# A change to a kernel

A Trainium2 kernel in raw Bass. Each change is traced through the code before it is run; then its result is given, and at the end why.

## The inputs

From the reference program:

~~~python
kernel_name = 'mk_cond_resid_d2_seqx_r8_5d1e61'
~~~

The reference program's inputs, by name, type and shape:

~~~text
x: float32 [32, 32, 512]
itok_Bx16_0_63: int32 [32, 16]
itok_B_207_1644: int32 [32]
itok_B_0_7: int32 [32]
L0_cond_Wq: float32 [4096, 512]
L0_cond_Wk: float32 [1024, 512]
L0_cond_Wv: float32 [1024, 512]
L0_cond_Wo: float32 [512, 4096]
L0_cond_q_norm_w: float32 [128]
L0_cond_k_norm_w: float32 [128]
L0_cond_k_cache: float32 [64, 32, 8, 128]
L0_cond_v_cache: float32 [64, 32, 8, 128]
L1_cond_W: float32 [512, 512]
L1_cond_Wr: float32 [8, 512]
L1_cond_A: float32 [8, 16, 512]
L1_cond_B: float32 [8, 512, 16]
~~~

## The kernel

This version passes the check below. Parts that the changes do not touch are left out, as marked.

~~~python
from contextlib import ExitStack
import concourse.bass as bass
from concourse import mybir
ALU = mybir.AluOpType
ACT = mybir.ActivationFunctionType
AX = mybir.AxisListType
F32 = mybir.dt.float32
F32R = mybir.dt.float32r
I32 = mybir.dt.int32
BF16 = mybir.dt.bfloat16
P = 128
BATCH, SEQ, HID = 32, 32, 512
D, HQ, HK = 128, 32, 8
PAGES, PSIZE, NPP = 64, 32, 16
L = NPP * PSIZE
REP = HQ // HK
GK = 2
GROUPS = HK // GK
TILES = BATCH * SEQ // P
ROWS = P // SEQ
PAIRS = ROWS * GK
KC = HID // P
LC = L // P
PPC = P // PSIZE
KEYS = L + SEQ
SLOTS = 4
HALVES = 10
PARTS = GROUPS * HALVES + 4
NBLK = 3
GQ = GK * REP
TOKENS_CACHED = PAGES * PSIZE
SCALE = 1.0 / float(D) ** 0.5
EPS = 1e-6
BIG = 1e30
# ... lines 35 to 49 left out
def program(nc, xT, x, kv, wqkv, wo, block_table, seqlens, lang, qw, kw, inv_freq, w1T, aT, bT, out, y_dram):
    mask_dram = nc.dram_tensor("mask_rows", (BATCH, KEYS), BF16, kind="Internal").ap()
    ctx = ExitStack()
    with ctx:
        sb = lambda n, s, d=F32: ctx.enter_context(nc.sbuf_tensor(n, s, d))
        pb = lambda n, s: ctx.enter_context(nc.psum_tensor(n, s, F32))
        sem = lambda n: ctx.enter_context(nc.semaphore(n))
        w_hi = sb("w_hi", [P, NBLK, KC, 512], F32R)
        w_lo = sb("w_lo", [P, NBLK, KC, 512], F32R)
# ... lines 59 to 61 left out
        x_raw = sb("x_raw", [P, KC, P])
        x_hi = sb("x_hi", [P, KC, P], F32R)
        x_lo = sb("x_lo", [P, KC, P], F32R)
        raw = sb("raw", [P, 512])
        rope_u = sb("rope_u", [P, 512])
        rope_v = sb("rope_v", [P, 512])
        squares = sb("squares", [P, 512], BF16)
# ... lines 69 to 75 stand in the diff
        qT_hi = sb("qT_hi", [P, GK, ROWS, REP, SEQ], F32R)
        qT_lo = sb("qT_lo", [P, GK, ROWS, REP, SEQ], F32R)
        kv_rows = sb("kv_rows", [P, ROWS, LC, 2 * GK * D])
        kT = sb("kT", [P, SLOTS, 2, KEYS], F32R)
        k_new = sb("k_new", [P, ROWS, GK, 2, SEQ], F32R)
        soft = sb("soft", [P, 2 * KEYS + 2 * (L + P)])
        scores = soft[:, 0:2 * KEYS].rearrange("p (a n) -> p a n", a=2)
        probs = soft[:, 2 * KEYS:].rearrange("p (a n) -> p a n", a=2)
# ... lines 84 to 86 left out
        pT = sb("pT", [P, L + P])
        oT_hi = sb("oT_hi", [P, GQ, P], F32R)
        oT_lo = sb("oT_lo", [P, GQ, P], F32R)
        mask = sb("mask", [P, ROWS, KEYS], BF16)
        y_tile = sb("y_tile", [P, HID])
        ident = sb("ident", [P, P])
        cos = sb("cos", [P, TILES, D // 2])
        sin = sb("sin", [P, TILES, D // 2])
        table = sb("table", [P, 4, D])
        norm_w = sb("norm_w", [P, 2, D])
        warm = sb("warm", [P, 1])
        minus_half = sb("minus_half", [P, REP])
        half_pi = sb("half_pi", [P, 1])
        row_i = sb("row_i", [BATCH, 1], I32)
        row_f = sb("row_f", [BATCH, 1])
# ... lines 102 to 104 left out
        row_base = sb("row_base", [P, BATCH * LC])
        step_idx = sb("step_idx", [P, ROWS * LC], I32)
        expert = sb("expert", [P, E_])
        SX = pb("SX", [P, 1024])
        PT = pb("PT", [P, 1024])
        O = pb("O", [P, 512])
# ... lines 111 to 117 stand in the diff
                 "kT_done kT_hi_ready kT_ready mask_made mask_stored mask0_in mask1_in "
                 "s_done min_ready exp_done rden_ready probs_ready "
                 "pT_done pT_ready pv_done o_hi_ready o_ready y_done "
                 "l1_turned l1_thi l1_tlo l1_h l1_hcopy l1_g l1_e l1_gh l1_ghT l1_ghThi l1_ghTlo "
                 "l1_base l1_sum l1_out trig_w step_idx_ready base_ready warm").split()
        sm = {n: sem(n) for n in names}
        kv_in = [sem(f"kv{b}_in") for b in range(ROWS)]
        l1_y_in = [sem(f"l1_y{b}_in") for b in range(ROWS)]
        freq = y_tile[:, 288:288 + D // 2]
        seq_i = y_tile.bitcast(I32)[:, 352:352 + BATCH]
        lang_i = y_tile.bitcast(I32)[:, 384:384 + BATCH]
# ... lines 129 to 133 left out
        pair_gt = rope_u[:, :].rearrange("p (t e f) -> p t e f", t=TILES, e=E_)
        pair_eq = rope_v[:, :].rearrange("p (t e f) -> p t e f", t=TILES, e=E_)
# ... lines 136 to 150 left out
        wide = [SX[:, 0:512], SX[:, 512:1024], PT[:, 0:512], PT[:, 512:1024], O[:, :], KT[:, :]]
        narrow = [PROJ, MISC]
        y_turned = lambda t: lambda c: (wo_hi[:, t, c * P:(c + 1) * P], wo_lo[:, t, c * P:(c + 1) * P])
        SX_AT = 512 - 9 * SEQ
# ... lines 155 to 161 stand in the diff
        L1_LO_AT = ((6, 2), (6, 3), (6, 6), (6, 7))
        WO_FIRST = 2 * NBLK
        def half_parts(m):
            if m < WO_FIRST:
# ... lines 166 to 185 left out
        key_index = rope_v[:, :]
        BLOCK_AT = (1, 3, 5)
        L1_SUB = 10
        def next_tile(g, t):
            return (g + 1, 0) if isinstance(t, int) and t == TILES - 1 else (g, t + 1)
        def table_parts(t):
            c, s = ((a[:, t, :] if isinstance(t, int) else a[:, bass.ds(t, 1), :].rearrange("p a n -> p (a n)"))
# ... lines 193 to 201 left out
        def _(sp):
# ... lines 203 to 207 left out
            def load_half(g, m):
                src = (wqkv[bass.ds(g * NBLK + m // 2, 1), :, :] if m < WO_FIRST
# ... lines 210 to 217 left out
            def load_l1(m):
                sp.wait_ge(sm["w_lo_ready"], GROUPS * HALVES + m - 1)
                if m < 2:
                    dst, src = stage[:, m, :, :], w1T.rearrange("p (c n) -> p c n", c=KC)[:, 2 * m:2 * m + 2, :]
                else:
                    dst, src = l1_stage(m), aT.rearrange("p (c n) -> p c n", c=KC) if m == 2 else bT[:, :]
                sp.dma_start(dst, src).then_inc(sm["stage1_in" if m % 2 else "stage0_in"], 16)
            def load_x(i, tn):
                sp.wait_ge(sm["x_ready"], i)
                sp.nop(nofuse=True)
                sp.dma_start(x_raw[:, :, :], xT[bass.ds(tn, 1), :, :].rearrange("a p n -> p (a n)")
                             .rearrange("p (c n) -> p c n", c=KC)).then_inc(sm["xT_in"], 16)
            def load_mask(i, t, half):
# ... lines 231 to 233 left out
                sp.dma_start(mask[:, 2 * half:2 * half + 2, :].rearrange("p b n -> p (b n)"),
                             rows.to_broadcast([P, 2 * KEYS])).then_inc(sm["mask1_in" if half else "mask0_in"], 16)
            sp.dma_start(pages_i, block_table.to_broadcast([P, BATCH * NPP])).then_inc(sm["bt_in"], 16)
            sp.dma_start(x_raw[:, :, :], xT[0, :, :].rearrange("p (c n) -> p c n", c=KC)).then_inc(sm["xT_in"], 16)
# ... lines 238 to 240 left out
            sp.wait_ge(sm["mask_made"], 1)
            sp.dma_start(mask_dram[:, :], y_tile.bitcast(BF16)[0:BATCH, 0:KEYS]).then_inc(sm["mask_stored"], 16)
# ... lines 243 to 246 left out
            for half in range(2):
                sp.dma_start(mask[:, 2 * half:2 * half + 2, :].rearrange("p b n -> p (b n)"),
                             mask_dram[2 * half:2 * half + 2, :].rearrange("(a b) n -> a (b n)", a=1)
                             .to_broadcast([P, 2 * KEYS])).then_inc(sm["mask1_in" if half else "mask0_in"], 16)
            sp.wait_ge(sm["x_ready"], 1)
            sp.dma_start(x_raw[:, :, :], xT[1, :, :].rearrange("p (c n) -> p c n", c=KC)).then_inc(sm["xT_in"], 16)
# ... lines 253 to 255 left out
            sp.wait_ge(sm["trig"], 2 + ROWS)
            def body(g, t, final):
                i = g * TILES + t
                fixed = isinstance(t, int)
                last = final and fixed and t == TILES - 1
# ... lines 261 to 268 left out
                sp.dma_start(y_tile[:, :], y_rows[bass.ds(t, 1), :, :].rearrange("a p n -> p (a n)")
# ... lines 270 to 273 left out
                if not last:
# ... lines 275 to 284 left out
                if not last:
# ... lines 286 to 295 left out
                if last:
                    for b in range(ROWS):
                        n = 1 if b == ROWS - 1 else 2
# ... lines 299 to 304 left out
                sp.dma_start(y_rows[bass.ds(t, 1), :, :].rearrange("a p n -> p (a n)"), y_tile[:, :]
# ... lines 306 to 308 left out
            for t in range(TILES):
                sp.wait_ge(sm["l1_sum"], t + 1)
                sp.dma_start(out_rows[t, :, :], y_all[:, t, :]).then_inc(sm["l1_out"], 16)
            sp.wait_ge(sm["l1_out"], 16 * TILES)
# ... lines 313 to 325 stand in the diff
                mm = three_pass(PROJ[:, :], xs, lambda c: (w_hi[:, k, c, :], w_lo[:, k, c, :]), n, first, KC - 1)
                if first + n == KC:
                    mm.then_inc(sm["proj_done"], 1)
            def turn_keys(i, p):
                b, h = p // GK, p % GK
                n = i * PAIRS + p
                if h == 0:
                    pe.wait_ge(kv_in[b], (i + 1) * 16 * LC)
                if not (isinstance(n, int) and n == 0):
                    pe.wait_ge(sm["kT_ready"], n)
# ... lines 336 to 352 stand in the diff
            def score(i, p):
                b, h = p // GK, p % GK
                n = i * PAIRS + p
                if p < GK:
# ... lines 357 to 366 left out
            def turn_probs(i, p):
                b = p // GK
                pe.wait_ge(sm["probs_ready"], i * PAIRS + p + 1)
                for c in range(LC):
                    nc.tensor.transpose(PT[:, c * P:(c + 1) * P], probs[:, p % 2, c * P:(c + 1) * P], ident[:, :])
                nc.tensor.transpose(PT[:, L:L + P], probs[:, p % 2, new_rows(b)], ident[:, :]
                                    ).then_inc(sm["pT_done"], 1)
            def weigh(i, p):
                b, h = p // GK, p % GK
                pe.wait_ge(sm["pT_ready"], i * PAIRS + p + 1)
                pe.wait_ge(sm["o_ready"], CREDIT + i * PAIRS + p)
                if p == 0:
                    pe.wait_ge(sm["v_own_ready"], i + 1)
                cols = slice(h * D, (h + 1) * D)
                for c in range(LC):
                    nc.tensor.matmul(O[:, 0:P], kv_rows[:, b, c, GK * D + h * D:GK * D + (h + 1) * D], pT[:, c * P:(c + 1) * P],
                                     start=c == 0, stop=False)
                nc.tensor.matmul(O[:, 0:P], v_own[:, b, cols], pT[:, L:L + P], start=False, stop=True
                                 ).then_inc(sm["pv_done"], 1)
            def project_out(i, h, part, wcount):
                first, n = part
                if h == 0 and first == 0:
                    pe.wait_ge(sm["y_added"], CREDIT + i)
                pe.wait_ge(sm["w_lo_ready"], wcount + 2 * h)
                pe.wait_ge(sm["o_ready"], CREDIT + i * PAIRS + PAIRS - GK + h + 1)
                mm = three_pass(MISC[:, :], lambda c: (oT_hi[:, c, :], oT_lo[:, c, :]),
                                lambda c: (wo_hi[:, c, :], wo_lo[:, c, :]), n, h * REP + first, GQ - 1)
                if h == GK - 1 and first + n == REP:
                    mm.then_inc(sm["y_done"], 1)
            pe.wait_ge(sm["ident_ready"], 2)
# ... lines 397 to 409 stand in the diff
            turn_q(0, 1)
            score(0, 1)
            def body(g, t, final):
                i = g * TILES + t
                fixed = isinstance(t, int)
                end_of_group = fixed and t == TILES - 1
                last = final and end_of_group
                wcount = g * HALVES + (HALVES if end_of_group else 0)
                fill = [[(0, c) for c in range(KC)], [(1, 0), (1, 1)], [(1, 2), (1, 3)],
                        [(2, 0), (2, 1)], [(2, 2), (2, 3)], [], [], []]
                for p in range(PAIRS):
                    turn_probs(i, p)
                    if p + 3 < PAIRS:
                        turn_keys(i, p + 3)
                    elif not last:
                        turn_keys(i + 1, p + 3 - PAIRS)
                    if p == PAIRS - 1:
                        project_out(i, 0, (0, REP // 2), g * HALVES + WO_FIRST + 2)
                    if p + 2 < PAIRS:
                        score(i, p + 2)
                    elif not last:
# ... lines 431 to 444 stand in the diff
            def turn_y(t):
                for c in range(KC):
                    tr = nc.tensor.transpose(wide[t % 6][:, c * P:(c + 1) * P], y_all[:, t, c * P:(c + 1) * P], ident[:, :])
                tr.then_inc(sm["l1_turned"], 1)
# ... lines 449 to 459 left out
            def turn_gh(t):
# ... lines 461 to 463 left out
                nc.tensor.transpose(narrow[t % 2][:, 0:P], gh[:, t, :], ident[:, :]).then_inc(sm["l1_ghT"], 1)
            def up(t):
                pe.wait_ge(sm["l1_ghTlo"], t + 1)
                ah, al = x_hi[:, t % 4, :], x_lo[:, t % 4, :]
# ... lines 468 to 499 left out
        def _(act):
            act.dma_start(seq_i[:, :], seqlens.to_broadcast([P, BATCH])).then_inc(sm["pos_in"], 16)
            act.dma_start(freq[:, :], inv_freq.to_broadcast([P, D // 2])).then_inc(sm["pos_in"], 16)
            act.dma_start(row_i[:, :], seqlens.rearrange("a b -> b a")).then_inc(sm["row_in"], 16)
            act.dma_start(norm_w[:, 0, :], qw.to_broadcast([P, D])).then_inc(sm["consts_in"], 16)
            act.dma_start(norm_w[:, 1, :], kw.to_broadcast([P, D])).then_inc(sm["consts_in"], 16)
            act.dma_start(lang_i[:, :], lang.to_broadcast([P, BATCH])).then_inc(sm["lang_in"], 16)
            def sines():
                act.wait_ge(sm["trig"], 2)
                nc.scalar.activation(cos[:, :, :], cos[:, :, :], ACT.Sin, bias=half_pi[:, 0:1], scale=-1.0
                                     ).then_inc(sm["const_ready"], 1)
                nc.scalar.activation(sin[:, :, :], sin[:, :, :], ACT.Sin).then_inc(sm["const_ready"], 1)
            def take_block(i, k):
                act.wait_ge(sm["sq_ready"], i * NBLK + k)
                act.wait_ge(sm["proj_done"], i * NBLK + k + 1)
                act.wait_ge(sm["uv_ready"], i * NBLK + k)
                if k == 0:
                    nc.scalar.activation(raw[:, 0:GK * D], PROJ[:, 0:GK * D], ACT.Copy)
                    act.wait_ge(sm["v_own_ready"], i)
                    nc.scalar.activation(v_next[:, :], PROJ[:, GK * D:512], ACT.Copy).then_inc(sm["raw_ready"], 1)
                else:
                    nc.scalar.activation(raw[:, :], PROJ[:, :], ACT.Copy).then_inc(sm["raw_ready"], 1)
            def square_block(i, k):
                act.wait_ge(sm["raw_ready"], i * NBLK + k + 1)
                act.wait_ge(sm["ms_ready"], i * NBLK + k)
                n = GK if k == 0 else REP
                for r in range(n):
                    sq = nc.scalar.activation(squares[:, r * D:(r + 1) * D], raw[:, r * D:(r + 1) * D], ACT.Square,
                                              accum_out=sumsq[:, k, r:r + 1])
                sq.then_inc(sm["sq_ready"], 1)
            def keep_v(i):
                act.wait_ge(sm["raw_ready"], i * NBLK + 1)
                act.wait_ge(sm["pv_done"], CREDIT + i * PAIRS)
                act.nop(nofuse=True)
                for b in range(ROWS):
                    rows = slice(b * SEQ, (b + 1) * SEQ)
                    kept = nc.scalar.activation(v_own[rows, b, :], v_next[rows, :], ACT.Copy)
                kept.then_inc(sm["v_own_ready"], 1)
            def take_kT(i, p):
                act.wait_ge(sm["kT_done"], i * PAIRS + p + 1)
                nc.scalar.activation(kT[:, p % SLOTS, 0, 0:L], KT[:, :], ACT.Copy).then_inc(sm["kT_hi_ready"], 1)
            def take_kT_new(i):
                act.wait_ge(sm["kT_new_done"], i + 1)
                act.wait_ge(sm["slots_ready"], 2 * i)
                nc.scalar.activation(k_new[:, :, :, 0, :].rearrange("p b h s -> p h b s"),
                                     K_NEW.rearrange("p (h b s) -> p h b s", h=GK, b=ROWS), ACT.Copy
                                     ).then_inc(sm["kT_new_hi_ready"], 1)
            def take_qT(i, h):
                act.wait_ge(sm["q_turned"], i * GK + h + 1)
                src = PROJ if h else MISC
                nc.scalar.activation(qT_hi[:, h, :, :, :].rearrange("p b r s -> p r b s"),
                                     src[:, :].rearrange("p (r b s) -> p r b s", r=REP, b=ROWS), ACT.Copy
                                     ).then_inc(sm["qT_hi_ready"], 1)
            def take_pT(i, p):
                act.wait_ge(sm["pT_done"], i * PAIRS + p + 1)
                nc.scalar.activation(pT[:, :], PT[:, 0:L + P], ACT.Copy).then_inc(sm["pT_ready"], 1)
            def exponent(i, p):
                act.wait_ge(sm["min_ready"], CREDIT + i * PAIRS + p + 1)
                nc.scalar.activation(probs[:, p % 2, 0:KEYS], scores[:, p % 2, :], ACT.Exp, bias=min_all[:, p:p + 1],
                                     scale=-1.0, accum_out=den[:, p:p + 1]).then_inc(sm["exp_done"], 1)
            def round_half(n, m, hi, src):
                act.wait_ge(sm["stage1_in" if m % 2 else "stage0_in"], (n // 2 + m // 2 + 1) * 16)
                nc.scalar.activation(hi, src, ACT.Copy).then_inc(sm["w_hi_ready"], 1)
            def round_weights(g, t, p, final):
                for m in range(HALVES):
# ... lines 565 to 570 left out
                    else:
                        act.wait_ge(sm["proj_done"], (g + 1) * TILES * NBLK - NBLK + m // 2 + 1)
                    round_half(group * HALVES, m, half_parts(m)[0], stage[:, m % 2, :, :])
                for m in range(4):
                    if final and (t, p) == L1_HI_AT[m]:
                        act.wait_ge(sm["proj_done"], GROUPS * TILES * NBLK - NBLK + max(m - 1, 0) + 1)
                        round_half(GROUPS * HALVES, m, l1_parts(m)[0], l1_stage(m))
            act.wait_ge(sm["setup"], 1)
            nc.scalar.activation(warm[:, :], half_pi[:, 0:1], ACT.Sin).then_inc(sm["warm"], 1)
            def startup_block(k, in_count, src):
                for half in range(2):
                    c = 2 * half
# ... lines 583 to 588 stand in the diff
            startup_block(1, 0, lambda half: w1_stage[:, 2 * half:2 * half + 2, :])
            act.wait_ge(sm["warm"], 1)
# ... lines 591 to 603 stand in the diff
            take_kT(0, 2)
            act.dma_start(y_dram[:, :], x[:, :]).then_inc(sm["y_init"], 16)
            take_qT(0, 1)
            act.wait_ge(sm["v_zero"], 1)
            keep_v(0)
            exponent(0, 1)
            def body(g, t, final):
# ... lines 611 to 630 stand in the diff
                    if not last and p == PAIRS - 1:
                        keep_v(i + 1)
                    if isinstance(t, int):
                        round_weights(g, t, p, final)
            walk(act, body)
            def take_h(t):
                act.wait_ge(sm["l1_h"], t + 1)
                nc.scalar.activation(h_all[:, t, :], narrow[t % 2][:, 0:ER + E_], ACT.Copy).then_inc(sm["l1_hcopy"], 1)
            for t in range(TILES):
# ... lines 640 to 642 left out
                nc.scalar.activation(wo_hi[:, t, :], wide[t % 6], ACT.Copy).then_inc(sm["l1_thi"], 1)
# ... lines 644 to 649 left out
            for t in range(TILES):
                act.wait_ge(sm["l1_ghT"], t + 1)
                nc.scalar.activation(x_hi[:, t % 4, :], narrow[t % 2][:, 0:P], ACT.Copy).then_inc(sm["l1_ghThi"], 1)
        @block.vector
        def _(dve):
            V = nc.vector
            count = [0]
            def setup(ins):
                count[0] += 1
                ins.then_inc(sm["setup"], 1)
                dve.wait_ge(sm["setup"], count[0])
# ... lines 661 to 674 left out
                        rest_half(GROUPS * HALVES, m, lo, hi, l1_stage(m))
            def startup_rest(k, src):
                for half in range(2):
                    c = 2 * half
# ... lines 679 to 686 stand in the diff
            def rotate(i, k):
                dve.wait_ge(sm["raw_ready"], i * NBLK + k + 1)
                dve.wait_ge(sm["sum_ready"], i * NBLK + k)
                dve.wait_ge(sm["rot_ready"], i * NBLK + k)
                dve.wait_ge(sm["table_ready"], (i + 1) * 8)
                n, tc = (GK, 2) if k == 0 else (REP, 0)
                w = n * D
                V.tensor_tensor(rope_u[:, 0:w].rearrange("p (r d) -> p r d", d=D), raw[:, 0:w].rearrange("p (r d) -> p r d", d=D),
                                table[:, tc:tc + 1, :].to_broadcast([P, n, D]), ALU.mult)
                r4 = lambda a: a[:, 0:w].rearrange("p (r f d) -> p r f d", r=n, f=2)
                V.scalar_tensor_tensor(r4(rope_v)[:, :, 0, :], r4(raw)[:, :, 1, :], -1.0,
                                       table[:, tc + 1:tc + 2, 0:64].to_broadcast([P, n, 64]), ALU.mult, ALU.mult)
                V.tensor_tensor(r4(rope_v)[:, :, 1, :], r4(raw)[:, :, 0, :],
                                table[:, tc + 1:tc + 2, 64:128].to_broadcast([P, n, 64]), ALU.mult
                                ).then_inc(sm["uv_ready"], 1)
            def mean_square(i, k):
                n = GK if k == 0 else REP
                dve.wait_ge(sm["sq_ready"], i * NBLK + k + 1)
                V.tensor_scalar(meansq[:, k, 0:n], sumsq[:, k, 0:n], 1.0 / D, EPS, ALU.mult, ALU.add
                                ).then_inc(sm["ms_ready"], 1)
            def minimum(i, p):
# ... lines 708 to 710 left out
                if not (isinstance(n, int) and n < 2):
# ... lines 712 to 715 left out
                V.tensor_tensor_reduce(scores[:, p % 2, :], SX[:, SX_AT:SX_AT + KEYS], mask[:, b, :], 1.0, BIG,
                                       ALU.add, ALU.min, min_all[:, p:p + 1]).then_inc(sm["min_ready"], 1)
            def normalise(i, p):
# ... lines 719 to 721 left out
                V.tensor_scalar(probs[:, p % 2, 0:KEYS], probs[:, p % 2, 0:KEYS], rden[:, p:p + 1], None, ALU.mult
                                ).then_inc(sm["probs_ready"], 1)
            def take_o(i, p):
                b, h = p // GK, p % GK
                dve.wait_ge(sm["pv_done"], CREDIT + i * PAIRS + p + 1)
                src = O[:, 0:P].rearrange("p (r s) -> p r s", r=REP)
                hi = oT_hi[:, h * REP:(h + 1) * REP, b * SEQ:(b + 1) * SEQ]
                lo = oT_lo[:, h * REP:(h + 1) * REP, b * SEQ:(b + 1) * SEQ]
# ... lines 730 to 732 left out
            def rest_kT(i, p):
                dve.wait_ge(sm["kT_hi_ready"], i * PAIRS + p + 1)
                V.tensor_tensor(kT[:, p % SLOTS, 1, 0:L], KT[:, :], kT[:, p % SLOTS, 0, 0:L].bitcast(F32), ALU.subtract
                                ).then_inc(sm["kT_ready"], 1)
            def rest_kT_new(i):
                dve.wait_ge(sm["kT_new_hi_ready"], i + 1)
                V.tensor_tensor(k_new[:, :, :, 1, :].rearrange("p b h s -> p h b s"),
                                K_NEW.rearrange("p (h b s) -> p h b s", h=GK, b=ROWS),
                                k_new[:, :, :, 0, :].rearrange("p b h s -> p h b s").bitcast(F32), ALU.subtract
                                ).then_inc(sm["kT_new_ready"], 1)
            def fill_slots(i, half):
                dve.wait_ge(sm["kT_new_ready"], i + 1)
                n = i * PAIRS + half * SLOTS
                if not (isinstance(n, int) and n == 0):
                    dve.wait_ge(sm["s_done"], n)
                V.tensor_copy(kT[:, :, :, L:KEYS],
                              k_new[:, 2 * half:2 * half + 2, :, :, :].rearrange("p b h z s -> p (b h) z s")
                              ).then_inc(sm["slots_ready"], 1)
            def rest_qT(i, h):
                dve.wait_ge(sm["qT_hi_ready"], i * GK + h + 1)
                turned = lambda q: q[:, h, :, :, :].rearrange("p b r s -> p r b s")
                src = PROJ if h else MISC
                V.tensor_tensor(turned(qT_lo), src[:, :].rearrange("p (r b s) -> p r b s", r=REP, b=ROWS),
                                turned(qT_hi).bitcast(F32), ALU.subtract).then_inc(sm["qT_ready"], 1)
            def add_y(i, dst):
                dve.wait_ge(sm["y_done"], CREDIT + i + 1)
                dve.wait_ge(sm["y_in"], (i + 1) * 16)
                V.tensor_tensor(dst, y_tile[:, :], MISC[:, :], ALU.add).then_inc(sm["y_added"], 1)
            setup(V.memset(half_pi[:, :], 1.5707963267948966))
            setup(V.memset(minus_half[:, :], -0.5))
            per_row = lambda a, j: a[j * SEQ:(j + 1) * SEQ, :].rearrange("p (t j) -> p t j", j=ROWS)[:, :, j]
            dve.wait_ge(sm["pos_in"], 32)
            dve.wait_ge(sm["iota_ready"], ROWS)
            for j in range(ROWS):
                setup(V.tensor_copy(pos[j * SEQ:(j + 1) * SEQ, :], per_row(seq_i, j)))
            setup(V.tensor_scalar(pos[:, :], pos[:, :], in_page[:, 0:1], None, ALU.add))
            half_d = D // 2
            ang, turns = (a[:, :].rearrange("p (t n) -> p t n", t=TILES) for a in (rope_u, raw))
            setup(V.tensor_tensor(ang, pos[:, :].rearrange("p (t a) -> p t a", a=1).to_broadcast([P, TILES, half_d]),
                                  freq[:, :].rearrange("p (a n) -> p a n", a=1).to_broadcast([P, TILES, half_d]), ALU.mult))
            setup(V.tensor_scalar(turns, ang, 0.15915494309189535, MAGIC, ALU.mult, ALU.add))
            setup(V.tensor_scalar(turns, turns, -MAGIC, None, ALU.add))
            setup(V.scalar_tensor_tensor(sin[:, :, :], turns, -TWO_PI_1, ang, ALU.mult, ALU.add))
            setup(V.scalar_tensor_tensor(sin[:, :, :], turns, -TWO_PI_2, sin[:, :, :], ALU.mult, ALU.add))
            setup(V.scalar_tensor_tensor(sin[:, :, :], turns, -TWO_PI_3, sin[:, :, :], ALU.mult, ALU.add))
            V.tensor_scalar(sin[:, :, :], sin[:, :, :], -PI_LOW, PI_LOW, ALU.max, ALU.min).then_inc(sm["trig"], 1)
            dve.wait_ge(sm["trig"], 1)
# ... lines 780 to 792 stand in the diff
            dve.wait_ge(sm["const_ready"], 2)
            first_table = table_parts(0)
            for dst, a, w in first_table:
                V.tensor_tensor(dst, a, w, ALU.mult).then_inc(sm["table_ready"], 1)
            startup_rest(1, lambda half: w1_stage[:, 2 * half:2 * half + 2, :])
            dve.wait_ge(sm["trig"], 2)
# ... lines 799 to 812 stand in the diff
            rotate(0, 2)
            normalise(0, 0)
            mean_square(0, 2)
            rest_kT(0, 2)
            split_x(1)
            dve.wait_ge(sm["lang_in"], 16)
            for j in range(ROWS):
                V.tensor_copy(lang_t[j * SEQ:(j + 1) * SEQ, :], per_row(lang_i, j)).then_inc(sm["trig"], 1)
            rest_qT(0, 1)
            minimum(0, 1)
            def body(g, t, final):
                i = g * TILES + t
# ... lines 825 to 830 stand in the diff
                        normalise(i + 1, 0)
                    if p + 2 < PAIRS:
                        minimum(i, p + 2)
                    elif not last:
# ... lines 835 to 837 left out
                    if p + 3 < PAIRS:
                        rest_kT(i, p + 3)
                    elif not last:
                        rest_kT(i + 1, p + 3 - PAIRS)
                    if not last:
                        if p in (1, 2, 4):
# ... lines 844 to 855 stand in the diff
                if not (final and fixed and t >= TILES - 2):
                    split_x(i + 2)
                add_y(i, y_all[:, TILES - 1, :] if last else y_tile[:, :])
            walk(dve, body)
# ... lines 860 to 872 left out
            gating(V.tensor_tensor(gate, ex.rearrange("p (a e) -> p a e", a=1).to_broadcast(te),
                                   lang_t[:, :].rearrange("p (t a) -> p t a", a=1).to_broadcast(te), ALU.is_equal))
            gating(V.scalar_tensor_tensor(lg, gate, 5.0, h_all[:, :, ER:ER + E_], ALU.mult, ALU.add))
            gating(V.tensor_tensor(lower, ex.rearrange("p (a f) -> p a f", a=1).to_broadcast([P, E_, E_]),
                                   ex.rearrange("p (e a) -> p e a", a=1).to_broadcast([P, E_, E_]), ALU.is_lt))
            other = lg.rearrange("p t (a f) -> p t a f", a=1).to_broadcast(tee)
            own = lg.rearrange("p t (e a) -> p t e a", a=1).to_broadcast(tee)
            gating(V.tensor_tensor(pair_gt, other, own, ALU.is_gt))
            gating(V.tensor_tensor(pair_eq, other, own, ALU.is_equal))
            gating(V.tensor_tensor(pair_eq, pair_eq, lower.rearrange("p (a e) f -> p a e f", a=1).to_broadcast(tee), ALU.mult))
            gating(V.tensor_tensor(pair_gt, pair_gt, pair_eq, ALU.add))
            gating(V.tensor_reduce(rank, pair_gt, AX.X, ALU.add))
            gating(V.tensor_reduce(top, lg, AX.X, ALU.max))
            gating(V.tensor_tensor(lg, lg, top.rearrange("p (t a) -> p t a", a=1).to_broadcast(te), ALU.subtract))
            assert gs[0] == L1_SUB
            dve.wait_ge(sm["l1_e"], 1)
            gating(V.scalar_tensor_tensor(gate, rank, 1.5, expo, ALU.is_lt, ALU.mult))
            gating(V.tensor_reduce(total, gate, AX.X, ALU.add))
            gating(V.reciprocal(total, total))
            gating(V.tensor_scalar(total, total, 2.0, None, ALU.mult))
            gating(V.tensor_tensor(gate, gate, total.rearrange("p (t a) -> p t a", a=1).to_broadcast(te), ALU.mult))
            for t in range(TILES):
                V.tensor_tensor(gh[:, t, :].rearrange("p (e r) -> p e r", e=E_),
                                h_all[:, t, 0:ER].rearrange("p (e r) -> p e r", e=E_),
                                gate[:, t, :].rearrange("p (e a) -> p e a", a=1).to_broadcast([P, E_, R_]), ALU.mult
                                ).then_inc(sm["l1_gh"], 1)
            def rest_ghT(t):
                dve.wait_ge(sm["l1_ghThi"], t + 1)
                V.tensor_tensor(x_lo[:, t % 4, :], narrow[t % 2][:, 0:P], x_hi[:, t % 4, :].bitcast(F32), ALU.subtract
# ... lines 902 to 904 left out
            for t in range(TILES):
                dve.wait_ge(sm["l1_base"], t + 1)
                V.tensor_tensor(y_all[:, t, :], wide[t % 6], y_all[:, t, :], ALU.add).then_inc(sm["l1_sum"], 1)
# ... lines 908 to 910 left out
        def _(pool):
            G = nc.gpsimd
            G.memset(ident[:, :], 0.0).then_inc(sm["ident_ready"], 1)
            pool.wait_ge(sm["ident_ready"], 1)
            G.affine_select(out=ident[:, :], in_=ident[:, :], compare_op=ALU.not_equal, fill=1.0, base=0,
                            pattern=[[-1, P]], channel_multiplier=1).then_inc(sm["ident_ready"], 1)
            for j in range(ROWS):
                if j > 0:
                    pool.wait_ge(sm["iota_ready"], j)
                G.iota(in_page[j * SEQ:(j + 1) * SEQ, :], [[0, 1]], base=0, channel_multiplier=1,
                       allow_small_or_imprecise_dtypes=True).then_inc(sm["iota_ready"], 1)
            pool.wait_ge(sm["iota_ready"], ROWS)
            G.iota(key_index, [[1, L]], base=0, channel_multiplier=0, allow_small_or_imprecise_dtypes=True
                   ).then_inc(sm["iota_ready"], 1)
            pool.wait_ge(sm["iota_ready"], ROWS + 1)
            G.iota(expert[:, :], [[1, E_]], base=0, channel_multiplier=0, allow_small_or_imprecise_dtypes=True
                   ).then_inc(sm["iota_ready"], 1)
            def gather(b, first, n):
                for c in range(first, first + n):
                    G.indirect_dma_start(kv_rows[:, b, c, :], None, kv[:, :],
                                         bass.IndirectOffsetOnAxis(ap=step_idx[:, b * LC + c:b * LC + c + 1], axis=0)
                                         ).then_inc(kv_in[b], 16)
            def take_indices(t, nth):
                pool.nop(nofuse=True)
                G.tensor_copy(step_idx[:, :], row_base[:, bass.ds(t * (ROWS * LC), ROWS * LC)]
                              ).then_inc(sm["step_idx_ready"], 1)
                pool.wait_ge(sm["step_idx_ready"], nth)
                pool.nop(nofuse=True)
            def make_table(i, tn):
# ... lines 940 to 945 stand in the diff
                pool.wait_ge(sm["uv_ready"], nth)
# ... lines 947 to 962 stand in the diff
            pool.wait_ge(sm["bt_in"], 16)
            G.tensor_copy(pages_f, pages_i).then_inc(sm["idx_ready"], 1)
            pool.wait_ge(sm["idx_ready"], 1)
            for j in range(PPC):
                q = slice(j * PSIZE, (j + 1) * PSIZE)
                G.tensor_scalar(row_base[q, :], pages_f[q, :].rearrange("p (a j) -> p a j", j=PPC)[:, :, j],
                                float(PSIZE), in_page[q, 0:1], ALU.mult, ALU.add).then_inc(sm["idx_ready"], 1)
# ... lines 970 to 978 stand in the diff
            pool.wait_ge(sm["const_ready"], 2)
            make_table(1, 1)
            def body(g, t, final):
                i = g * TILES + t
                fixed = isinstance(t, int)
                last = final and fixed and t == TILES - 1
# ... lines 985 to 989 left out
                b = ROWS - 1
# ... lines 991 to 993 left out
                if last:
                    return
                rotate_sum(i + 1, 0)
                if fixed and t == TILES - 1:
                    G.tensor_scalar(row_base[:, :], row_base[:, :], float(TOKENS_CACHED), 0.0, ALU.add, ALU.add
                                    ).then_inc(sm["base_ready"], 1)
                    pool.wait_ge(sm["base_ready"], g + 1)
                for row in range(ROWS):
# ... lines 1002 to 1004 left out
                rotate_sum(i + 1, 1)
                next_values(1)
                rotate_sum(i + 1, 2)
# ... lines 1008 to 1011 left out
def kernel(x, itok_Bx16_0_63, itok_B_207_1644, itok_B_0_7, L0_cond_Wq, L0_cond_Wk, L0_cond_Wv, L0_cond_Wo,
# ... lines 1013 to 1018 left out
    x2 = np.asarray(x).reshape(BATCH * SEQ, HID)
    xT = x2.reshape(TILES, P, KC, P).transpose(0, 3, 2, 1).reshape(TILES, P, KC * P)
    k4 = np.asarray(L0_cond_k_cache).reshape(TOKENS_CACHED, GROUPS, GK * D)
    v4 = np.asarray(L0_cond_v_cache).reshape(TOKENS_CACHED, GROUPS, GK * D)
    kv = np.concatenate([k4, v4], axis=2).transpose(1, 0, 2).reshape(GROUPS * TOKENS_CACHED, 2 * GK * D)
    wq, wk, wv, wo = (np.asarray(a) for a in (L0_cond_Wq, L0_cond_Wk, L0_cond_Wv, L0_cond_Wo))
    blocks = []
    for g in range(GROUPS):
        n = GK * D
        blocks.append(chunked(np.concatenate([wk[g * n:(g + 1) * n], wv[g * n:(g + 1) * n]], axis=0).T))
        for h in range(GK):
            r = (g * GK + h) * REP * D
            blocks.append(chunked(wq[r:r + REP * D].T))
    wo_l = wo.T.reshape(GROUPS * 2, REP, D, HID).transpose(0, 2, 1, 3).reshape(GROUPS * 2, D, REP * HID)
# ... lines 1033 to 1053 left out
~~~

## The check

Each version is built for the chip and then run in the instruction-level simulator with its race detector on. The run must end, and the outputs must be finite and agree with the reference within bounds. A version can fail by a data race, a semaphore race, a deadlock, NaN or inf, wrong values, a read of memory that it has not written, or a refusal by the build. The simulator fills memory that was never written with NaN and refuses most reads of bytes that still belong to an earlier tile. The race detector takes semaphore waits and drains, with what follows from them, as order. Queue order serves between TensorE's matmuls and transposes, except in the row-tile case below; on another engine it does not order a compute instruction's write after an earlier compute instruction's read, whatever the distance. It also counts as data races, when nothing orders them, two engines on one PSUM bank and 32-partition quadrant, reads included; two matmuls from different row tiles of one tiling mode into one bank and quadrant; and two Pool instructions in which different Q7 cores both read or both write the same 16 partitions, the cores being counted from each operand's start partition. A wait on an engine's compute instruction covers its earlier compute instructions. Most reads of SBUF or PSUM bytes last written under another tensor's name are refused, padding included.

## Change 1, to the kernel above

~~~diff
--- before.py
+++ after.py
@@ -69,7 +69,7 @@
         sumsq = sb("sumsq", [P, NBLK, REP])
         meansq = sb("meansq", [P, NBLK, REP])
         rstd = sb("rstd", [P, REP])
-        q_rot = sb("q_rot", [P, 512])
+        q_rot = sb("q_rot", [P, GK, 512])
         k_rot = sb("k_rot", [P, GK * D])
         v_next = sb("v_next", [P, GK * D])
         v_own = sb("v_own", [P, ROWS, GK * D])
@@ -111,7 +111,7 @@
         KT = pb("KT", [P, 512])
         PROJ = pb("PROJ", [P, 512])
         MISC = pb("MISC", [P, 512])
-        names = ("pos_in row_in consts_in lang_in bt_in ident_ready iota_ready setup trig const_ready idx_ready v_zero "
+        names = ("pos_in row_in row_ready consts_in lang_in bt_in ident_ready iota_ready setup trig const_ready idx_ready v_zero "
                  "stage0_in stage1_in w1_in w_hi_ready w_lo_ready xT_in x_hi_ready x_ready y_init y_in y_added y_stored "
                  "proj_done raw_ready sq_ready ms_ready pow_ready uv_ready sum_ready rot_ready table_ready "
                  "kT_new_done kT_new_hi_ready kT_new_ready slots_ready q_turned qT_hi_ready qT_ready v_own_ready "
@@ -155,7 +155,7 @@
         score_parts = ((0, 9 * SEQ), (9 * SEQ, KEYS))
         def new_rows(b):
             return slice(L - b * SEQ, L - b * SEQ + P)
-        K_NEW = PROJ[:, 0:GK * P]
+        K_NEW = MISC[:, 0:GK * P]
         HI_AT = ((6, 1), (6, 2), (6, 4), (6, 6), (7, 0), (7, 2), (0, 0), (0, 1), (0, 4), (0, 5))
         LO_AT = ((6, 2), (6, 3), (6, 5), (6, 7), (7, 1), (7, 3), (0, 1), (0, 2), (0, 5), (0, 6))
         L1_HI_AT = ((6, 1), (6, 2), (6, 5), (6, 6))
@@ -313,13 +313,11 @@
         @block.tensor
         def _(pe):
             xs = lambda c: (x_hi[:, c, :], x_lo[:, c, :])
-            def proj(i, k, part, wcount, new_keys_first=False):
+            def proj(i, k, part, wcount):
                 first, n = part
                 if first == 0:
                     if k == 0:
                         pe.wait_ge(sm["x_ready"], i + 1)
-                    if k == NBLK - 1 and new_keys_first:
-                        pe.wait_ge(sm["kT_new_ready"], i + 1)
                     pe.wait_ge(sm["raw_ready"], i * NBLK + k)
                 if first % 2 == 0:
                     pe.wait_ge(sm["w_lo_ready"], wcount + 2 * k + (first + n - 1) // 2 + 1)
@@ -336,17 +334,20 @@
                 for c in range(LC):
                     tr = nc.tensor.transpose(KT[:, c * P:(c + 1) * P], kv_rows[:, b, c, h * D:(h + 1) * D], ident[:, :])
                 tr.then_inc(sm["kT_done"], 1)
-            def turn_k(i, blocks):
+            def turn_k(i):
                 pe.wait_ge(sm["rot_ready"], i * NBLK + 1)
-                pe.wait_ge(sm["raw_ready"], i * NBLK + blocks)
                 for h in range(GK):
                     tr = nc.tensor.transpose(K_NEW[:, h * P:(h + 1) * P], k_rot[:, h * D:(h + 1) * D], ident[:, :])
                 tr.then_inc(sm["kT_new_done"], 1)
             def turn_q(i, h):
                 pe.wait_ge(sm["rot_ready"], i * NBLK + 2 + h)
+                if h == 0:
+                    pe.wait_ge(sm["kT_new_ready"], i + 1)
+                else:
+                    pe.wait_ge(sm["raw_ready"], i * NBLK + NBLK)
                 dst = PROJ if h else MISC
                 for r in range(REP):
-                    tr = nc.tensor.transpose(dst[:, r * P:(r + 1) * P], q_rot[:, r * D:(r + 1) * D], ident[:, :])
+                    tr = nc.tensor.transpose(dst[:, r * P:(r + 1) * P], q_rot[:, h, r * D:(r + 1) * D], ident[:, :])
                 tr.then_inc(sm["q_turned"], 1)
             def q_of(b, h):
                 return tuple(q[:, h, b, :, :].rearrange("p r s -> p (r s)") for q in (qT_hi, qT_lo))
@@ -397,13 +398,13 @@
             halves = ((0, KC // 2), (KC // 2, KC // 2))
             for half in halves:
                 proj(0, 0, half, 0)
-            turn_keys(0, 0)
             for half in halves:
                 proj(0, 1, half, 0)
-            turn_k(0, 2)
+            turn_keys(0, 0)
+            turn_k(0)
+            proj(0, 2, halves[0], 0)
+            turn_q(0, 0)
             turn_keys(0, 1)
-            turn_q(0, 0)
-            proj(0, 2, halves[0], 0, True)
             score(0, 0)
             proj(0, 2, halves[1], 0)
             turn_keys(0, 2)
@@ -431,14 +432,14 @@
                         score(i + 1, p + 2 - PAIRS)
                     for k, c in fill[p] if not last else []:
                         proj(i + 1, k, (c, 1), wcount)
-                    if not last and p == 4:
+                    if not last and p == 3:
                         pe.wait_ge(sm["y_added"], CREDIT + i)
+                        turn_k(i + 1)
+                    if not last and p == 5:
                         turn_q(i + 1, 0)
-                    if not last and p == 5:
-                        turn_k(i + 1, NBLK)
+                    weigh(i, p)
                     if not last and p == 6:
                         turn_q(i + 1, 1)
-                    weigh(i, p)
                 project_out(i, 0, (REP // 2, REP // 2), g * HALVES + WO_FIRST + 2)
                 project_out(i, 1, (0, REP), g * HALVES + WO_FIRST + 2)
             walk(pe, body)
@@ -583,6 +584,8 @@
                     if in_count:
                         act.wait_ge(sm["stage1_in" if half else "stage0_in"], in_count)
                     nc.scalar.activation(w_hi[:, k, c:c + 2, :], src(half), ACT.Copy).then_inc(sm["w_hi_ready"], 1)
+            act.wait_ge(sm["xT_in"], 16)
+            nc.scalar.activation(x_hi[:, :, :], x_raw[:, :, :], ACT.Copy).then_inc(sm["x_hi_ready"], 1)
             startup_block(0, 32, lambda half: stage[:, half, :, :])
             sines()
             act.wait_ge(sm["w1_in"], 16)
@@ -591,13 +594,13 @@
             nc.scalar.activation(warm[:, :], half_pi[:, 0:1], ACT.Exp).then_inc(sm["warm"], 1)
             take_block(0, 0)
             square_block(0, 0)
-            take_kT(0, 0)
             take_block(0, 1)
             square_block(0, 1)
+            take_kT(0, 0)
             take_kT_new(0)
-            take_kT(0, 1)
             startup_block(2, 48, lambda half: stage[:, half, :, :])
             take_qT(0, 0)
+            take_kT(0, 1)
             exponent(0, 0)
             take_block(0, 2)
             square_block(0, 2)
@@ -611,20 +614,21 @@
                 i = g * TILES + t
                 last = final and isinstance(t, int) and t == TILES - 1
                 for p in range(PAIRS):
+                    if not last and p == PAIRS - 1:
+                        take_qT(i + 1, 1)
                     take_pT(i, p)
                     if p + 3 < PAIRS:
                         take_kT(i, p + 3)
                     elif not last:
                         take_kT(i + 1, p + 3 - PAIRS)
+                    if not last and p == 3:
+                        take_kT_new(i + 1)
                     if not last and p == 5:
                         take_qT(i + 1, 0)
-                        take_kT_new(i + 1)
                     if p + 2 < PAIRS:
                         exponent(i, p + 2)
                     elif not last:
                         exponent(i + 1, p + 2 - PAIRS)
-                    if not last and p == 6:
-                        take_qT(i + 1, 1)
                     if not last and p in (0, 2, 4):
                         take_block(i + 1, p // 2)
                         square_block(i + 1, p // 2)
@@ -679,8 +683,9 @@
                     rest_half(2 * k, half, w_lo[:, k, c:c + 2, :], w_hi[:, k, c:c + 2, :], src(half))
             def split_x(i):
                 dve.wait_ge(sm["xT_in"], (i + 1) * 16)
-                dve.wait_ge(sm["proj_done"], i * NBLK)
-                V.tensor_copy(x_hi[:, :, :], x_raw[:, :, :]).then_inc(sm["x_hi_ready"], 1)
+                if not (isinstance(i, int) and i == 0):
+                    dve.wait_ge(sm["proj_done"], i * NBLK)
+                    V.tensor_copy(x_hi[:, :, :], x_raw[:, :, :]).then_inc(sm["x_hi_ready"], 1)
                 dve.wait_ge(sm["x_hi_ready"], i + 1)
                 V.tensor_tensor(x_lo[:, :, :], x_raw[:, :, :], x_hi[:, :, :].bitcast(F32), ALU.subtract
                                 ).then_inc(sm["x_ready"], 1)
@@ -780,13 +785,6 @@
             V.scalar_tensor_tensor(cos[:, :, :], sin[:, :, :], -1.0, sin[:, :, :], ALU.mult, ALU.max
                                    ).then_inc(sm["trig"], 1)
             split_x(0)
-            dve.wait_ge(sm["row_in"], 16)
-            dve.wait_ge(sm["iota_ready"], 2 + ROWS)
-            setup(V.tensor_copy(row_f[:, :], row_i[:, :]))
-            mask_row = y_tile.bitcast(BF16)[0:BATCH, 0:KEYS]
-            setup(V.memset(mask_row[:, L:KEYS], 0.0))
-            V.tensor_scalar(mask_row[:, 0:L], key_index[0:BATCH, :], row_f[:, 0:1], BIG, ALU.is_ge, ALU.mult
-                            ).then_inc(sm["mask_made"], 1)
             startup_rest(0, lambda half: stage[:, half, :, :])
             dve.wait_ge(sm["consts_in"], 32)
             setup(V.tensor_scalar(norm_w[:, 0, :], norm_w[:, 0, :], -SCALE, None, ALU.mult))
@@ -799,14 +797,22 @@
             dve.wait_ge(sm["mask_made"], 1)
             rotate(0, 0)
             mean_square(0, 0)
-            rest_kT(0, 0)
             rotate(0, 1)
             mean_square(0, 1)
+            dve.wait_ge(sm["uv_ready"], 2)
+            V.tensor_tensor(rope_u[:, :], rope_u[:, :], rope_v[:, :], ALU.add).then_inc(sm["sum_ready"], 1)
+            dve.wait_ge(sm["sum_ready"], 2)
+            dve.wait_ge(sm["pow_ready"], 2)
+            dve.wait_ge(sm["rot_ready"], 1)
+            V.tensor_tensor(q_rot[:, 0, :].rearrange("p (r d) -> p r d", d=D), rope_u[:, :].rearrange("p (r d) -> p r d", d=D),
+                            rstd[:, :].rearrange("p (r a) -> p r a", a=1).to_broadcast([P, REP, D]), ALU.mult
+                            ).then_inc(sm["rot_ready"], 1)
+            rest_kT(0, 0)
             rest_kT_new(0)
             fill_slots(0, 0)
-            rest_kT(0, 1)
             startup_rest(2, lambda half: stage[:, half, :, :])
             rest_qT(0, 0)
+            rest_kT(0, 1)
             dve.wait_ge(sm["w_lo_ready"], 4)
             V.memset(probs[:, :, KEYS:L + P], 0.0)
             minimum(0, 0)
@@ -825,6 +831,8 @@
                 fixed = isinstance(t, int)
                 last = final and fixed and t == TILES - 1
                 for p in range(PAIRS):
+                    if not last and p == PAIRS - 1:
+                        rest_qT(i + 1, 1)
                     if p + 1 < PAIRS:
                         normalise(i, p + 1)
                     elif not last:
@@ -844,12 +852,11 @@
                             rotate(i + 1, p // 2)
                         if p in (1, 3, 5):
                             mean_square(i + 1, p // 2)
+                        if p == 3:
+                            rest_kT_new(i + 1)
                         if p == 5:
                             rest_qT(i + 1, 0)
-                            rest_kT_new(i + 1)
                             fill_slots(i + 1, 0)
-                        if p == 6:
-                            rest_qT(i + 1, 1)
                     take_o(i, p)
                     if fixed:
                         rest_weights(g, t, p, final)
@@ -940,6 +947,10 @@
                 pool.wait_ge(sm["uv_ready"], i * NBLK)
                 for dst, a, w in table_parts(tn):
                     G.tensor_tensor(dst, a, w, ALU.mult).then_inc(sm["table_ready"], 1)
+            def make_rstd(i, k):
+                n = GK if k == 0 else REP
+                pool.wait_ge(sm["ms_ready"], i * NBLK + k + 1)
+                G.tensor_tensor(rstd[:, 0:n], meansq[:, k, 0:n], minus_half[:, 0:n], ALU.pow).then_inc(sm["pow_ready"], 1)
             def rotate_sum(i, k):
                 n = GK if k == 0 else REP
                 nth = i * NBLK + k + 1
@@ -947,16 +958,16 @@
                 pool.nop(nofuse=True)
                 w = n * D
                 G.tensor_tensor(rope_u[:, 0:w], rope_u[:, 0:w], rope_v[:, 0:w], ALU.add).then_inc(sm["sum_ready"], 1)
-                pool.wait_ge(sm["ms_ready"], nth)
-                G.tensor_tensor(rstd[:, 0:n], meansq[:, k, 0:n], minus_half[:, 0:n], ALU.pow).then_inc(sm["pow_ready"], 1)
+                make_rstd(i, k)
                 pool.wait_ge(sm["sum_ready"], nth)
                 pool.wait_ge(sm["pow_ready"], nth)
                 if k == 0:
                     pool.wait_ge(sm["kT_new_done"], i)
                     dst = k_rot[:, :]
                 else:
-                    pool.wait_ge(sm["q_turned"], i * GK + k - 1)
-                    dst = q_rot[:, :]
+                    if not (isinstance(i, int) and i == 0):
+                        pool.wait_ge(sm["q_turned"], i * GK + k - 2)
+                    dst = q_rot[:, k - 1, :]
                 G.tensor_tensor(dst.rearrange("p (r d) -> p r d", d=D), rope_u[:, 0:w].rearrange("p (r d) -> p r d", d=D),
                                 rstd[:, 0:n].rearrange("p (r a) -> p r a", a=1).to_broadcast([P, n, D]), ALU.mult
                                 ).then_inc(sm["rot_ready"], 1)
@@ -970,9 +981,18 @@
             pool.wait_ge(sm["idx_ready"], 1 + PPC)
             take_indices(0, 1)
             gather(0, 0, LC)
+            pool.wait_ge(sm["row_in"], 16)
+            pool.wait_ge(sm["iota_ready"], 2 + ROWS)
+            G.tensor_copy(row_f[:, :], row_i[:, :]).then_inc(sm["row_ready"], 1)
+            pool.wait_ge(sm["row_ready"], 1)
+            mask_row = y_tile.bitcast(BF16)[0:BATCH, 0:KEYS]
+            G.memset(mask_row[:, L:KEYS], 0.0).then_inc(sm["row_ready"], 1)
+            pool.wait_ge(sm["row_ready"], 2)
+            G.tensor_scalar(mask_row[:, 0:L], key_index[0:BATCH, :], row_f[:, 0:1], BIG, ALU.is_ge, ALU.mult
+                            ).then_inc(sm["mask_made"], 1)
             G.memset(v_own[:, :, :], 0.0).then_inc(sm["v_zero"], 1)
             rotate_sum(0, 0)
-            rotate_sum(0, 1)
+            make_rstd(0, 1)
             gather(1, 0, LC)
             rotate_sum(0, 2)
             gather(2, 0, LC)
~~~

### Trace

1. Hunks in order.
 - `q_rot` becomes `[P, GK, 512]`.
 - Semaphore `row_ready` is added.
 - `K_NEW` moves from PROJ to MISC.
 - `proj` loses its `kT_new_ready` wait.
 - `turn_k` loses `raw_ready`. `turn_q` gains `kT_new_ready` (h=0) or `raw_ready` (h=1).
 - PE startup is reordered. In the body, `turn_k` is at p=3, `turn_q(.,0)` at p=5 and `turn_q(.,1)` after `weigh` at p=6.
 - ACT makes `x_hi` for tile 0, and its startup and body are reordered.
 - DVE skips `x_hi` for i=0, drops the mask code, performs the (0,1) rotation sum, and is reordered.
 - Pool gets `make_rstd`, a new `q_turned` count, and the mask code.

2. Space. The printed large tensors give w 49152, x 6144, raw/rope 6144, squares 1024, `q_rot` 4096, k_rot/v_next/v_own 6144, qT 8192, kv_rows 32768, kT 17408, k_new 2048, soft 9472, pT 2560, oT 8192, mask 4352, y_tile 2048, ident 512, cos/sin 4096, table 2048, norm_w 1024, row_base 512. These sum to 167936 bytes. Lines 59 to 61 and a few others are left out, so no total can be formed. Growth is 2048 bytes per partition. Reading those three lines as `wo_hi`, `wo_lo` and `stage` (40960) gives 208896 plus under 1 KiB of small tensors, against about 208 KiB. Nothing printed exceeds the limit.

3. MISC in the steady body: can `turn_k(i+1)` overwrite live data? MISC holds the output of tile i-1 until `add_y(i-1)`. At p=3 PE first does `pe.wait_ge(sm["y_added"], CREDIT + i)`, the same count `project_out` uses. `add_y(i-1)` ends the previous DVE body and needs nothing from body i. Next, `turn_q(i+1,0)` waits `kT_new_ready >= i+2`, raised by `rest_kT_new`, which itself followed ACT's `kT_new_hi_ready`. So both readers of the bank are done, and they never overlap each other. `project_out(i,0,...)` at p=7 overwrites the turned q. The `if p < GK:` branch in `score` has its waits in left-out lines 357 to 366, but `score(i+1,0)` at p=6 consumes qT hi and lo and stands before it, as it did before the change.

4. PROJ: `turn_q(i+1,1)` must not destroy block 2. `raw_ready, i * NBLK + NBLK` with i+1=1 is 6, i.e. `take_block(1,2)` at ACT p=4. At startup it is 3. The next `proj(i+2,0)` comes after `score(i+1,1)`. Dropping the `kT_new_ready` wait is harmless because K_NEW no longer lives in PROJ.

5. Does p=3 deadlock? PE `turn_k(1)` needs `rot_ready >= 4`. The block-0 product is in `fill[0]`, ACT squares at p=0, and DVE rotates at p=0 with `mean_square` at p=1. DVE's `rotate(1,1)` at p=2 already waits for `rot_ready >= 4`, so Pool must supply it by then. ACT's `take_kT_new(1)` waits `slots_ready >= 2`, which is `fill_slots(0,1)`. That call is in left-out lines; `score(0,4)` at PE p=2 needs those slots. DVE's `rest_kT_new` at p=3 waits only on ACT's p=3 copy, and PE needs no later DVE step first. The order is acyclic.

6. `k_new` write after read: `fill_slots(i,1)` reads it on DVE and `rest_kT_new(i+1)` writes it on DVE. Queue order would not suffice. ACT waited `slots_ready >= 2(i+1)` before raising `kT_new_hi_ready`, and DVE waits for that, so the chain closes.

7. p=5 to p=7. ACT `take_qT(i+1,0)` writes `qT_hi[:,0]`, last read by `score(i,6)` at p=4; the wait on `q_turned` covers earlier PE work. For h=1 the last reader is `score(i,7)` at p=5, before `turn_q` at p=6. `weigh(i,6)` needs `take_pT(i,6)` and `take_o(i,5)`, both ahead of the p=7 waits on ACT and DVE. `fill_slots(i+1,0)` needs s_done 8(i+1), and `score(i,7)` is issued at p=5 before `turn_q`.

8. `q_rot` counts. For i=1, k=1 the wait is `q_turned >= 1`, which is `turn_q(0,0)`, the last reader of half 0. For k=2 it is 2, the last reader of half 1. Middle tile i=10 gives 19 and 20, which likewise match. For i=0, k=2 no reader exists.

9. DVE's replacement sum: is `rope_u` still read by Pool? `rotate(0,1)` waited `rot_ready >= 1`. The sum waits `uv_ready >= 2`, and the product waits `sum_ready >= 2` and `pow_ready >= 2`. Could mixed producers make a semaphore race? Pool raises `sum_ready` to 1 and has passed its own wait before raising `rot_ready` to 1, which DVE awaited; DVE alone makes 2. Pool's third increment follows `uv_ready >= 3`, and `rotate(0,2)` waits `sum_ready` and `rot_ready >= 2`. `rot_ready` is ordered the same way. `rstd`: `make_rstd(0,1)` waits `ms_ready >= 2`, after DVE saw `rot_ready >= 1`. `make_rstd(0,2)` waits `ms_ready >= 3`, after DVE's read of rstd.

10. Startup progress. PE runs blocks 0 and 1, `turn_keys(0,0)`, `turn_k(0)`, then proj block 2 needing `w_lo_ready` 5. DVE reaches `startup_rest(2)` after `rest_kT_new(0)` and `fill_slots(0,0)`. Both need only `turn_k(0)`, which precedes that projection, and ACT's `take_kT_new(0)` precedes `startup_block(2)`. Then `turn_q(0,0)` and `turn_keys(0,1)` match ACT's `take_qT, take_kT` and DVE's `rest_qT, rest_kT`. No cycle appears.

11. Tile-0 `x_hi`: ACT waits `xT_in` 16 and raises `x_hi_ready` to 1; DVE waits 1 before making `x_lo`. SP reloads `x_raw` after `x_ready` 1, so ACT's read is ordered transitively. The `split_x(1)` write to `x_hi` follows proj_done 3.

12. The mask on Pool: operands are SBUF only and all start at partition 0, so core ownership agrees with the iota. `row_f` is written, awaited through `row_ready` 1, then read. The memset and the compare touch disjoint columns, 272 fp32 words in all, below `freq` at 288. DVE still waits `mask_made` before `rotate(0,0)` writes rope_v, and SP waits it before storing. Pool's earlier waits need `bt_in`, which SP issues before its mask wait. The Trainium skill does not say that Pool lacks `is_ge`; Pool already runs a two-op `tensor_scalar` with a pointer. The two `setup` increments went with their waits, and the helper recounts itself.

13. Weighing: the riskiest new access is `turn_k(i+1)` writing MISC at p=3, closed by the `y_added` wait in front and `kT_new_ready` behind. The DVE/Pool handover of `rope_u` is closed by `rot_ready`. The remaining doubt rests on left-out aliases and Pool's compare. The forecast is that the check is met.

Verdict before the run: it passes the check (chance of passing: 86 in 100).

### Result

The version passed the check. It also gave the right result on a Trainium2 chip.

## Why change 1 passed

A near version failed with a data race:

~~~text
RaceCondition: Single-core race (core 0)
READ(rope_u) without proper synchronization with prior op WRITE(rope_u) which is DVE instruction #34, but this READ is only synchronized with DVE instructions through #33.
Prior Instruction I-4812 : DVE TensorTensor wait:S[table_ready]>=8 out=[dt.float32@rope_u_set:[[512, 128], [1, 512]]] in=[dt.float32@raw_set:[[512, 128], [1, 512]], dt.float32@table_set:[[512, 128], [0, 4], [1, 128]]] op=AluOpType.mult 
Current Instruction I-4817 : DVE TensorTensor out=[dt.float32@rope_u_set:[[512, 128], [1, 512]]] in=[dt.float32@rope_u_set:[[512, 128], [1, 512]], dt.float32@rope_v_set:[[512, 128], [1, 512]]] op=AluOpType.add  update:S[sum_ready]++1
~~~

From that version to this one:

~~~diff
--- before.py
+++ after.py
@@ -800,4 +800,5 @@
             rotate(0, 1)
             mean_square(0, 1)
+            dve.wait_ge(sm["uv_ready"], 2)
             V.tensor_tensor(rope_u[:, :], rope_u[:, :], rope_v[:, :], ALU.add).then_inc(sm["sum_ready"], 1)
             dve.wait_ge(sm["sum_ready"], 2)
~~~

The change moves the startup sum for block 1 from Pool to DVE. In the kernel before the change, `rotate_sum(0, 1)` on Pool did it behind a `uv_ready` wait. Now DVE's `rotate(0, 1)` writes `rope_u` and both halves of `rope_v`, `mean_square(0, 1)` follows, and the same engine then adds `rope_u` and `rope_v`.

`dve.wait_ge(sm["uv_ready"], 2)` keeps this right. `rotate(0, 0)` gives count 1. The last multiply of `rotate(0, 1)` gives count 2, and a wait on it covers that engine's earlier writes.

The near version lacks only that line. Its message names the pair: I-4812, the multiply that writes `rope_u` (DVE instruction #34), and I-4817, the add that updates `sum_ready`, ordered only through #33. The `sq_ready` wait in `mean_square` does not cover #34, because ACT's squares depend on `raw`.

The rule comes from the check: waits and drains give order, and DVE queue order does not. The Vector page likewise says the DRAIN does not make a same-engine read after write safe. It also measured that one intervening DVE op removes the stale read, and here at least one op stands between each write and the add. Whether the near version would go wrong on the chip is not run. The passing version was right there.

The trace in hindsight. The forecast was right. Step 9 decided it with "The sum waits `uv_ready >= 2`". It asked about Pool readers and mixed producers, however, and never said that this wait orders DVE's own writes before DVE's own read, which is the near version's fault.

One detail of step 5 is false: it has DVE rotate block 0 at p=0, but the printed `if p in (1, 2, 4):` puts `rotate(i + 1, 0)` at p=1. That is still before `rotate(i + 1, 1)` at p=2 and `turn_k(i + 1)` at p=3, so the step's conclusion holds. Step 3 rested on left-out waits in `score` for the reuse of MISC at p=7. A printed line also closes it: `project_out(i,0,...)` waits for `o_ready` of pair 6, and `take_o(i, 6)` follows `rest_qT(i + 1, 0)` on DVE. Step 5 placed `fill_slots(0,1)` in left-out lines, and step 2 guessed three tensors. The pass settles the space doubt, Pool's compare and the hidden aliases for this build.

To carry over. When a step moves from another engine onto the DVE that produced its inputs, check that the consumer's wait on the producer moves with it, since DVE queue order alone does not order the read after the write.
